# A change to a kernel

A Trainium2 kernel in raw Bass. Each change is traced through the code before it is run; then its result is given, and at the end why.

## The inputs

The reference program's inputs, by name, type and shape:

~~~text
L0_attn_x: float32 [4, 1024, 128]
L0_attn_w_qkv: float32 [384, 128]
L0_attn_b_qkv: float32 [384]
L0_attn_w_lepe: float32 [128, 1, 3]
L0_attn_b_lepe: float32 [128]
L0_ffn_g_shared: float32 [128]
L0_ffn_W1_s: float32 [2, 128, 512]
L0_ffn_b1_s: float32 [2, 512]
L0_ffn_W2_s: float32 [2, 512, 128]
L0_ffn_b2_s: float32 [2, 128]
L0_ffn_g_routed: float32 [128]
L0_ffn_W1_r: float32 [8, 128, 512]
L0_ffn_b1_r: float32 [8, 512]
L0_ffn_W2_r: float32 [8, 512, 128]
L0_ffn_b2_r: float32 [8, 128]
L0_ffn_centroids: float32 [128, 8]
~~~

## The kernel

This version passes the check below. Parts that the changes do not touch are left out, as marked.

~~~python
import concourse.bass as bass
from concourse import mybir
from contextlib import ExitStack
P = 128
C = 128
B, T = 4, 1024
NTOK = B * T
TILES = NTOK // P
BT = T // P
H, D = 16, 8
HG, J = 4, 4
GF = J * D
HID = 512
HT = HID // P
ES, ER = 2, 8
E = ES + ER
CH = 512
NCH = NTOK // CH
CT = CH // P
SCALE = float(D) ** -0.5
LN_EPS = 1e-5
RMS_EPS = 1.1920929e-07
F32 = mybir.dt.float32
F32R = mybir.dt.float32r
ALU = mybir.AluOpType
ACT = mybir.ActivationFunctionType
AX = mybir.AxisListType
def wait_apart(eng, sem, value, passed):
    eng.wait_ge(sem, value)
    eng.sem_inc(passed, 1)
class Chain:
    def __init__(self, eng, sem, base=0, passed=None):
        self.eng, self.sem, self.base, self.n, self.passed = eng, sem, base, 0, passed
    def did(self, ins):
        ins.then_inc(self.sem, 1)
        self.n += 1
        return ins
    def settle(self, apart=False):
        self.eng.wait_ge(self.sem, self.base + self.n)
        if apart:
            self.eng.sem_inc(self.passed, 1)
def prologue(nc, keep, ffn, io, psum):
    QT = BT
    EH = E // 2
    STEPS = 6
    with ExitStack() as ctx:
        def sb(name, shape, dt=F32):
            return ctx.enter_context(nc.sbuf_tensor(name, shape, dt))
        def sem(name):
            return ctx.enter_context(nc.semaphore(name))
# ... lines 51 to 81 left out
        tr_g = psum[5]
        const_in = sem("p_const_in")
        ffn_in = sem("p_ffn_in")
        passed = sem("p_passed")
# ... lines 86 to 116 left out
        def _(sp):
            x_v = io["x"].rearrange("b (t p) c -> b p t c", p=P)
            for i in range(2):
                sp.dma_start(x_q[:, i, :, :], x_v[i, :, :, :]).then_inc(x_in[i], 16)
                if i == 0:
                    sp.dma_start(ident[:, :], io["ident"]).then_inc(const_in, 16)
                    sp.dma_start(gains[:, :], io["gains"]).then_inc(const_in, 16)
                    sp.dma_start(cent[:, :], io["cent"]).then_inc(const_in, 16)
                    sp.dma_start(rank[:, :, :], io["rank"]).then_inc(const_in, 16)
                    sp.dma_start(w2_in[:, :, :], io["w2"][:, 0:EH, :]).then_inc(w2_ld, 16)
            sp.dma_start(w1_in[:, :, :], io["w1"][:, 0:EH, :]).then_inc(w1_ld, 16)
# ... lines 128 to 141 left out
        @block.gpsimd
        def _(pool):
            for h in range(2):
                pool.wait_ge(w2_ld, 16 * (h + 1))
                with pool.Fori(0, EH) as k:
                    whole = w2_in[:, bass.ds(k, 1), :].rearrange("p a n -> p (a n)")
                    hi, lo = (m[:, bass.ds(k + h * EH, 1), :].rearrange("p a n -> p (a n)")
                              for m in (ffn["w2h"], ffn["w2l"]))
                    nc.gpsimd.tensor_copy(hi, whole).then_inc(w2_hi, 1)
                    pool.wait_ge(w2_hi, k + h * EH + 1)
                    nc.gpsimd.tensor_tensor(lo, whole, hi.bitcast(F32), ALU.subtract).then_inc(w2_used, 1)
        @block.vector
        def _(dve):
            dve.sem_inc(xrT_out, 2)
            def batch(b, i, pair):
# ... lines 157 to 183 left out
                for t in range(QT):
                    nc.vector.tensor_scalar(xn_q[i][:, t, :], xb[:, t, :], mv[:, t, 0:1], rstd[:, t:t + 1],
                                            ALU.subtract, ALU.mult).then_inc(xn_ok, 1)
                assert own_steps.n == STEPS
            def low_parts(b):
                for h in range(2):
                    cols = bass.ds(b * T + h * CH, CH)
                    dve.wait_ge(xr_hi, 2 * b + h + 1)
                    nc.vector.tensor_tensor(ffn["xrl"][:, cols], tr_r[h][:, :],
                                            ffn["xrh"][:, cols].bitcast(F32), ALU.subtract).then_inc(xrT_out, 1)
            def first_lows(h):
                for k in range(EH):
                    e = h * EH + k
                    dve.wait_ge(w1_hi, e + 1)
                    nc.vector.scalar_tensor_tensor(ffn["w1l"][:, e, :], w1_in[:, k, :], gains[:, e:e + 1],
                                                   ffn["w1h"][:, e, :].bitcast(F32),
                                                   ALU.mult, ALU.subtract).then_inc(w1_used, 1)
# ... lines 201 to 207 left out
            def wide(m):
                return m.rearrange("p (t a) -> p t a", a=1).broadcast_to([P, TILES, ER])
            r = Chain(dve, route)
            dve.wait_ge(th_ok, 1)
            r.did(nc.vector.tensor_scalar(score[:, :, :], th[:, :, :], 0.5, 0.5, ALU.mult, ALU.add))
            r.settle()
            r.did(nc.vector.reduce_sum(total[:, :], score[:, :, :], axis=AX.X))
            r.settle()
            r.did(nc.vector.reciprocal(rtotal[:, :], total[:, :]))
            for k in range(2):
                src = score if k == 0 else left
                r.did(nc.vector.reduce_max(best[:, :], src[:, :, :], axis=AX.X))
                r.settle()
                r.did(nc.vector.tensor_tensor(hit[:, :, :], src[:, :, :], wide(best[:, :]), ALU.is_ge))
                r.settle()
                r.did(nc.vector.tensor_tensor(hit[:, :, :], hit[:, :, :], rank[:, :, :], ALU.mult))
                r.settle()
                r.did(nc.vector.reduce_max(best[:, :], hit[:, :, :], axis=AX.X))
                r.settle()
                r.did(nc.vector.tensor_tensor(pick[k][:, :, :], hit[:, :, :], wide(best[:, :]), ALU.is_equal))
# ... lines 228 to 240 left out
        def _(act):
            act.sem_inc(xnT_out, 2)
            def first_matrix(k, h):
                e = h * EH + k
                nc.scalar.activation(ffn["w1h"][:, bass.ds(e, 1), :].rearrange("p a n -> p (a n)"), w1_in[:, k, :],
                                     ACT.Copy, scale=gains[:, bass.ds(e, 1)]).then_inc(w1_hi, 1)
            with act.Fori(0, B // 2) as pair:
                for i in range(2):
# ... lines 249 to 254 left out
                    for t in range(QT):
                        act.wait_ge(xn_ok, QT * b + t + 1)
                        nc.scalar.activation(xr_q[i][:, t, :], xn_q[i][:, t, :], ACT.Copy,
                                             scale=rrms[:, t:t + 1]).then_inc(xr_ok, 1)
                    for h in range(2):
                        act.wait_ge(xnT_full, 2 * b + h + 1 + 4)
# ... lines 261 to 266 left out
                    if i == 1:
                        act.wait_ge(w1_ld, 16 * (pair + 1))
                        act.wait_ge(const_in, 64)
                        for k in range(EH):
                            first_matrix(k, pair)
            act.wait_ge(logit_ok, 1)
            nc.scalar.activation(th[:, :, :], logit[:, 0:TILES * ER].rearrange("p (t e) -> p t e", e=ER),
                                 ACT.Tanh, scale=0.5).then_inc(th_ok, 1)
        @block.tensor
        def _(pe):
            pe.wait_ge(const_in, 64)
            pe.sem_inc(xnT_full, 4)
            for b in range(B):
                i = b % 2
                for h in range(2):
                    pe.wait_ge(xn_ok, QT * b + 4 * (h + 1))
                    pe.wait_ge(xnT_out, 2 * b + 2)
                    for k in range(4):
                        last = nc.tensor.transpose(tr_n[h][:, k * P:(k + 1) * P], xn_q[i][:, 4 * h + k, :],
                                                   ident[:, :])
                    last.then_inc(xnT_full, 1)
                for h in range(2):
                    pe.wait_ge(xr_ok, QT * b + 4 * (h + 1))
                    pe.wait_ge(xrT_out, 2 * b + 2)
                    for k in range(4):
                        last = nc.tensor.transpose(tr_r[h][:, k * P:(k + 1) * P], xr_q[i][:, 4 * h + k, :],
                                                   ident[:, :])
                    last.then_inc(xrT_full, 1)
                pe.wait_ge(xnT_out, 2 * b + 4)
                for t in range(b * BT, (b + 1) * BT):
                    last = nc.tensor.matmul(logit[:, t * ER:(t + 1) * ER], xnT[:, t * P:(t + 1) * P], cent[:, :],
                                            start=True, stop=True)
            last.then_inc(logit_ok, 1)
            pe.wait_ge(gate_ok, 1)
            flat = gate[:, :, :].rearrange("p t e -> p (t e)")
            for h in range(2):
                nc.tensor.transpose(tr_g[:, h * P:(h + 1) * P], flat[:, h * P:(h + 1) * P],
                                    ident[:, :]).then_inc(gateT_full, 1)
def experts(nc, keep, ffn, io, psum):
    NQ = E * HT
    NY = 1 + ER
    LAG = 3
    HB = 4
    TAIL_AT, CONV_AT = 10, 22
    with ExitStack() as ctx:
        def sb(name, shape, dt=F32):
            return ctx.enter_context(nc.sbuf_tensor(name, shape, dt))
        def sem(name):
            return ctx.enter_context(nc.semaphore(name))
# ... lines 316 to 356 left out
        block = ctx.enter_context(nc.Block())
        def chunks(eng, body):
            body(0, 0, False)
            with eng.Fori(0, (NCH - 2) // 2) as pair:
                body(pair * 2 + 1, 1, True)
                body(pair * 2 + 2, 0, True)
            body(NCH - 1, 1, True)
        def gate_slot(y):
            return (y - 1) % 2
        @block.sync
        def _(sp):
# ... lines 368 to 370 left out
            def load_x(c):
                sp.dma_start(x_c[:, :, :], x_v[bass.ds(c, 1), :, :, :].rearrange("a p t c -> p (a t) c"))\
                  .then_inc(x_c_in, 16)
            def store_rest(c):
                wait_apart(sp, rest_ok, c + 1, passed)
                sp.dma_start(rest_v[bass.ds(c, 1), :, :, :].rearrange("a p t c -> p (a t) c"), rest[:, :, :])\
                  .then_inc(rest_st, 16)
            def body(c, par, tail):
                for y in range(1, NY):
                    wait_apart(sp, y_out, c * NY + (y if y <= 2 else y + 1), passed)
                    src = gate_v[bass.ds(c, 1), y - 1, :, :]
                    sp.dma_start(gates[gate_slot(y)][:, :].rearrange("p (t n) -> p t n", n=P),
                                 src.broadcast_to([P, CT, P])).then_inc(gates_in[gate_slot(y)], 16)
                    if y == 4 and tail:
                        store_rest(c - 1)
                        load_x(c)
# ... lines 387 to 390 left out
            sp.wait_ge(rest_st, 16 * (NCH + 1))
        @block.tensor
        def _(pe):
            pe.sem_inc(down_ok, HB)
            pe.sem_inc(aux_full, 2)
            def up(c, q):
                e, ht = q // HT, q % HT
                toks = bass.ds(c * CH, CH)
                m = slice(ht * P, (ht + 1) * P)
                bank = hid_ps[q % HB]
                pe.wait_ge(gelu_ok, c * NQ + q + 1)
                nc.tensor.matmul(bank[:, :], ffn["w1h"][:, e, m], ffn["xrh"][:, toks], start=True, stop=False)
                nc.tensor.matmul(bank[:, :], ffn["w1h"][:, e, m], ffn["xrl"][:, toks], start=False, stop=False)
                nc.tensor.matmul(bank[:, :], ffn["w1l"][:, e, m], ffn["xrh"][:, toks], start=False, stop=True)\
                  .then_inc(hid_full, 1)
            def down(c, par, q):
# ... lines 407 to 413 left out
                pe.wait_ge(split_ok, c * NQ + q + 1 + 2)
                nc.tensor.matmul(bank[:, :], ffn["w2h"][:, e, m], hid_hi[q % HB][:, :], start=first, stop=False)
                nc.tensor.matmul(bank[:, :], ffn["w2l"][:, e, m], hid_hi[q % HB][:, :], start=False, stop=False)
                nc.tensor.matmul(bank[:, :], ffn["w2h"][:, e, m], hid_lo[q % HB][:, :], start=False, stop=last)\
                  .then_inc(down_ok, 1)
            def tail_transposes(c):
                pe.wait_ge(tail_ok, c + 1)
                pe.wait_ge(v_ok, 2 * (c // 2) + 2)
                for bank, src in ((aux[0], silu_g), (aux[1], lepe_g)):
                    for t in range(CT):
                        last = nc.tensor.transpose(bank[:, t * P:(t + 1) * P], src[:, t * P:(t + 1) * P], ident[:, :])
                    last.then_inc(aux_full, 1)
            def v_product(b, after):
                pe.wait_ge(silu_out, after)
                pe.wait_ge(rest_ok, after)
                for h in range(2):
                    nc.tensor.matmul(aux[h][:, :], wv[:, :], xnT[:, bass.ds(b * T + h * CH, CH)],
                                     start=True, stop=True).then_inc(v_full, 1)
            def body(c, par, tail):
                for q in range(NQ + LAG):
                    if q < NQ:
                        up(c, q)
                    if q == TAIL_AT and tail:
                        tail_transposes(c - 1)
                    if q == CONV_AT and par == 0:
                        v_product(c // 2, c)
                    if q >= LAG:
                        down(c, par, q - LAG)
# ... lines 442 to 444 left out
        def _(act):
            act.sem_inc(gelu_ok, HB)
            def tanh_part(c, par):
                act.wait_ge(acc_ok, (c + 1) * ER)
                nc.scalar.activation(tanh_g[:, :], acc[par][:, :], ACT.Tanh, scale=0.5).then_inc(tanh_ok, 1)
            def silu_part(c):
                act.wait_ge(aux_full, 2 * c + 1 + 2)
                nc.scalar.activation(silu_t[:, bass.ds(c * CT, CT), :],
                                     aux[0][:, :].rearrange("p (t n) -> p t n", n=P), ACT.Copy).then_inc(silu_out, 1)
# ... lines 454 to 473 left out
        def _(dve):
# ... lines 475 to 481 left out
            def split(c, q):
                dve.wait_ge(gelu_ok, c * NQ + q + 1 + HB)
                dve.wait_ge(down_ok, c * NQ + q + 1)
                nc.vector.tensor_copy(hid_hi[q % HB][:, :], hidden[q % 2][:, :]).then_inc(hi_ok, 1)
                dve.wait_ge(hi_ok, c * NQ + q + 1)
                nc.vector.tensor_tensor(hid_lo[q % HB][:, :], hidden[q % 2][:, :], hid_hi[q % HB][:, :].bitcast(F32),
                                        ALU.subtract).then_inc(split_ok, 1)
            def output(c, par, y):
                dve.wait_ge(down_ok, c * NQ + (ES + y) * HT + HB)
                bank = y_ps[(par + y) % 2]
                if y == 0:
                    nc.vector.scalar_tensor_tensor(acc[par][:, :], bank[:, :], b2s[:, 0:1],
                                                   xnT[:, bass.ds(c * CH, CH)], ALU.add, ALU.add)\
                      .then_inc(y_out, 1)
                    return
                slot = gate_slot(y)
                dve.wait_ge(gates_in[slot], 16 * (ER // 2) * c + 16 * ((y - 1) // 2 + 1))
# ... lines 499 to 502 left out
            def rest_part(c):
                dve.wait_ge(aux_full, 2 * c + 2 + 2)
                dve.wait_ge(x_c_in, 16 * (c + 1))
                dve.wait_ge(rest_st, 16 * (c + 1))
                nc.vector.tensor_tensor(rest[:, :, :], aux[1][:, :].rearrange("p (t n) -> p t n", n=P),
                                        x_c[:, :, :], ALU.add).then_inc(rest_ok, 1)
            def convolve(b, tails):
                dve.wait_ge(v_ok, 2 * b + 2)
                dve.wait_ge(tail_ok, tails)
                nc.vector.tensor_scalar(lepe[:, :], v_pad[:, 1:T + 1], cols[:, 1:2], cols[:, 3:4],
                                        ALU.mult, ALU.add).then_inc(conv_own, 1)
                dve.wait_ge(conv_own, 2 * b + 1)
                nc.vector.scalar_tensor_tensor(lepe[:, :], v_pad[:, 0:T], cols[:, 0:1], lepe[:, :],
                                               ALU.mult, ALU.add).then_inc(conv_own, 1)
                dve.wait_ge(conv_own, 2 * b + 2)
                nc.vector.scalar_tensor_tensor(lepe[:, :], v_pad[:, 2:T + 2], cols[:, 2:3], lepe[:, :],
                                               ALU.mult, ALU.add).then_inc(conv_ok, 1)
            def body(c, par, tail):
                for q in range(NQ):
                    split(c, q)
                    if q == TAIL_AT + 2 and tail:
                        rest_part(c - 1)
                    if q == CONV_AT + 3 and par == 0:
                        convolve(c // 2, c)
                    e, ht = (q - LAG - 1) // HT, (q - LAG - 1) % HT
                    if q > LAG and ht == HT - 1 and e >= ES - 1:
                        output(c, par, e - ES + 1)
                output(c, par, NY - 1)
            chunks(dve, body)
            rest_part(NCH - 1)
        @block.gpsimd
        def _(pool):
            def add(c, par, y):
                pool.wait_ge(y_out, c * NY + y + 1 + 2)
                pool.wait_ge(acc_ok, c * ER + y - 1)
                nc.gpsimd.tensor_tensor(acc[par][:, :], acc[par][:, :], gated[gate_slot(y)][:, :],
                                        ALU.add).then_inc(acc_ok, 1)
            def tail_part(c, par):
                wait_apart(pool, tanh_ok, c + 1, passed)
                own = Chain(pool, pool_own, 2 * c)
                own.did(nc.gpsimd.tensor_scalar(tanh_g[:, :], tanh_g[:, :], 0.5, 0.5, ALU.mult, ALU.add))
                own.settle()
                pool.wait_ge(aux_full, 2 * c + 2)
                own.did(nc.gpsimd.tensor_tensor(silu_g[:, :], acc[par][:, :], tanh_g[:, :], ALU.mult))
                own.settle()
                pool.wait_ge(conv_ok, c // 2 + 2)
                nc.gpsimd.tensor_tensor(lepe_g[:, :], lepe[:, par * CH:(par + 1) * CH], silu_g[:, :],
                                        ALU.mult).then_inc(tail_ok, 1)
            def body(c, par, tail):
                if tail:
                    tail_part(c - 1, 1 - par)
                for y in range(1, NY):
                    add(c, par, y)
            chunks(pool, body)
            tail_part(NCH - 1, 1)
def attention(nc, keep, io, psum):
    N = B * HG
    KT = T // P
    QH = T // CH
    SLOTS = QH * KT * J
    GROUPS = QH * KT
    HALVES = 2 * KT * J
    SB, MB = 3, 3
    W = 3 * GF
    ROWS = 32
    HI0, SECOND, THIRD, SHIFT = 0, D, 2 * D, 3 * D
    FRONT_ROUNDS, ROUNDS = 6, 10
    LEAD = 40
    FRONT_STEPS, POOL_OUT = 12, 1
    POOL_STEPS = FRONT_STEPS + QH * POOL_OUT
    AT_SHIFT1, AT_QKV, AT_K, AT_Q, AT_SHIFT0, AT_LAST_OUT = 29, (13, 17), (45, 49), (53, 57), 61, 7
    with ExitStack() as ctx:
        def sb(name, shape, dt=F32):
            return ctx.enter_context(nc.sbuf_tensor(name, shape, dt))
        def sem(name):
            return ctx.enter_context(nc.semaphore(name))
# ... lines 579 to 593 left out
        q_raw = [sb(f"q_raw{i}", [P, T], F32R) for i in range(2)]
        k_mask = [sb(f"k_mask{i}", [P, J, T], F32R) for i in range(2)]
        q_mask = [sb(f"q_mask{i}", [P, J, T], F32R) for i in range(2)]
        q_sh = [sb(f"q_sh{i}", [P, T], F32R) for i in range(2)]
        neg_half = [sb(f"neg_half{i}", [P, KT, J, 2]) for i in range(2)]
        neg_max = sb("neg_max", [P, KT, J, 1])
        prob = [sb(f"prob{i}", [P, J, CH]) for i in range(2)]
        pv_sb = sb("pv_sb", [P, CH])
        r_sum = sb("r_sum", [P, CT, J, 1])
        attn = [sb(f"attn{i}", [P, CT, J, D]) for i in range(2)]
        rest = [sb(f"rest_a{i}", [P, KT, GF]) for i in range(2)]
        result = [sb(f"result{i}", [P, CT, GF]) for i in range(2)]
        s_ps = psum[0:SB]
        m_ps = psum[SB:SB + MB]
        pv_ps = psum[6]
        bank = psum[7]
        const_in = sem("a_const_in")
        passed = sem("a_passed")
        stage_ok = sem("a_stage_ok")
        v_pad_ok = sem("a_v_pad_ok")
        mask_ok = sem("a_mask_ok")
        dve_own = sem("a_dve_own")
        cur_ok = sem("a_cur_ok")
        round_full = sem("a_round_full")
        round_free = sem("a_round_free")
# ... lines 619 to 625 left out
        max_full = sem("a_max_full")
        max_ok = sem("a_max_ok")
        neg_ok = sem("a_neg_ok")
        shift_hi = sem("a_shift_hi")
# ... lines 630 to 632 left out
        s_full = sem("a_s_full")
        exp_ok = sem("a_exp_ok")
        pv_ok = sem("a_pv_ok")
        pv_out = sem("a_pv_out")
        rsum_ok = sem("a_rsum_ok")
        attn_ok = sem("a_attn_ok")
        res_ok = sem("a_res_ok")
        rest_in = [sem(f"a_rest_in{i}") for i in range(2)]
        res_st = [sem(f"a_res_st{i}") for i in range(2)]
        ident, xnT, silu_t = keep["ident"], keep["xnT"], keep["silu_t"]
        block = ctx.enter_context(nc.Block())
        def items(eng, body):
            for n in (-2, -1, 0):
                body(n, n % 2)
            with eng.Fori(0, (N - 4) // 2) as pair:
                body(pair * 2 + 1, 1)
                body(pair * 2 + 2, 0)
            for n in range(N - 3, N + 1):
                body(n, n % 2)
        def has(n):
            if type(n) is not int:
                return True, True, True
            return 0 <= n < N, 0 <= n + 1 < N, n + 2 < N
        def after(n):
            return type(n) is not int or 1 <= n <= N
        def operands(eng, api, f, par):
            if not (type(f) is int and f < 2):
                wait_apart(eng, pre_ok, 2 * (f - 1), passed)
            api.tensor_copy(x_cur[par][:, :], xnT[:, bass.ds((f // HG) * T, T)]).then_inc(cur_ok, 1)
            api.tensor_copy(w_cur[par][:, :], w_all[:, bass.ds(f % HG, 1), :]
                                  .rearrange("p a n -> p (a n)")).then_inc(cur_ok, 1)
        def front(eng, api, f, par, own):
            eng.wait_ge(exp_f_ok, f + 1)
            wait_apart(eng, pre_ok, 2 * (f + 1), passed)
            qk = pre[:, :, 0:2 * GF]
            flat = feat[:, :, :, :].rearrange("p t j d -> p t (j d)")
            own.did(api.tensor_scalar(flat, qk, 0.0, None, ALU.max))
            own.did(api.tensor_scalar(expd[:, :, :], expd[:, :, :], 1.0, None, ALU.min))
            api.tensor_copy(v_raw[par][:, :, :, :].rearrange("p t j d -> p t (j d)"),
                                  pre[:, :, 2 * GF:W]).then_inc(front_ok, 1)
            own.settle()
            own.did(api.tensor_tensor(flat, flat, expd[:, :, :], ALU.add))
            own.settle()
            cos_w = cosine[:, :, :].rearrange("p t (a d) -> p t a d", a=1).broadcast_to([P, KT, 2 * J, D // 2])
            sin_w = sine[:, :, :].rearrange("p t (a d) -> p t a d", a=1).broadcast_to([P, KT, 2 * J, D // 2])
            even, odd = feat[:, :, :, 0:D:2], feat[:, :, :, 1:D:2]
            for dst, src, table in ((0, even, cos_w), (1, odd, sin_w), (2, even, sin_w), (3, odd, cos_w)):
                own.did(api.tensor_tensor(rope[dst][:, :, :, :], src, table, ALU.mult))
            own.settle()
            own.did(api.tensor_tensor(turned[:, :, :, 0:D:2], rope[0][:, :, :, :], rope[1][:, :, :, :],
                                            ALU.subtract))
            own.did(api.tensor_tensor(turned[:, :, :, 1:D:2], rope[2][:, :, :, :], rope[3][:, :, :, :],
                                            ALU.add))
            own.settle(apart=True)
            if not (type(f) is int and f < 2):
                wait_apart(eng, q_sh_ok, 2 * (f - 1), passed)
            st = stage[par]
            own.did(api.tensor_copy(st[:, :, :, HI0:D].rearrange("p t j d -> p (t j) d"),
                                          turned[:, :, :, :].rearrange("p t j d -> p (t j) d")))
            own.did(api.tensor_copy(st[:, :, 0:J, THIRD:THIRD + D], turned[:, :, 0:J, :]))
            own.did(api.tensor_copy(st[:, :, J:2 * J, SECOND:SECOND + D], turned[:, :, J:2 * J, :]))
            own.settle()
            api.tensor_tensor(st[:, :, 0:J, SECOND:SECOND + D], turned[:, :, 0:J, :],
                                    st[:, :, 0:J, HI0:D].bitcast(F32), ALU.subtract).then_inc(front_ok, 1)
            api.tensor_tensor(st[:, :, J:2 * J, THIRD:THIRD + D], turned[:, :, J:2 * J, :],
                                    st[:, :, J:2 * J, HI0:D].bitcast(F32), ALU.subtract).then_inc(front_ok, 1)
            assert own.n == FRONT_STEPS
        def ahead(n, par, s):
            a, m, f = has(n)
            if s < SLOTS - LEAD:
                return (n, par, s + LEAD) if a else None
            return (n + 1, 1 - par, s + LEAD - SLOTS) if m else None
        def rounds_before(n):
            if type(n) is int and n < 1:
                return sum(len(schedule(i)) for i in range(-2, n))
            if type(n) is not int or n <= N - 2:
                return rounds_before(0) + ROUNDS * n - 1
            return rounds_before(n - 1) + len(schedule(n - 1))
        def schedule(n):
            a, m, f = has(n)
            out = []
            if f:
                out += [(AT_QKV[h], "qkv", h) for h in range(2)]
            if a:
                out += [(AT_SHIFT1, "shift", 1)]
            if a:
                out += [(SLOTS // 2 + 5, "out", 0)]
            if m:
                out += [(AT_SHIFT0, "shift", 0)]
            if f:
                out += [(AT_K[h], "k", h) for h in range(2)] + [(AT_Q[h], "q", h) for h in range(2)]
            if after(n):
                out += [(AT_LAST_OUT, "out", 1)]
            return [(*r, i) for i, r in enumerate(sorted(out, key=lambda r: r[0]))]
        def at(n, slot):
            return [(kind, part, rounds_before(n) + i) for s, kind, part, i in schedule(n) if s == slot]
        @block.sync
        def _(sp):
            for dst, src in ((w_all, "wqkv"), (bias, "bqkv"), (cosine, "cosine"), (sine, "sine")):
                sp.dma_start(dst[:, :, :], io[src]).then_inc(const_in, 16)
            rest_v = io["rest_scratch"].rearrange("(b t p) (g f) -> p b g t f", p=P, t=KT, f=GF)
            out_v = io["out"].rearrange("b (h t p) (g f) -> p b g h t f", p=P, t=CT, f=GF)
            def body(n, par):
# ... lines 736 to 742 left out
                if m:
                    wait_apart(sp, raw_ok, 4 * (n + 2), passed)
                    if a:
                        sp.wait_ge(s_full, SLOTS * n)
                    if type(n) is int and n < 1:
                        sp.wait_ge(mask_ok, 2 if n < 0 else 4)
                    for j in range(J):
                        sp.dma_start(k_mask[1 - par][j * ROWS:(j + 1) * ROWS, j, :].bitcast(F32),
                                     k_raw[1 - par][j * ROWS:(j + 1) * ROWS, :].bitcast(F32)).then_inc(kmask_in[1 - par], 16)
                if after(n):
                    store(n - 1, 1)
                if a:
                    store(n, 0)
                if f:
                    wait_apart(sp, raw_ok, 4 * (n + 3), passed)
                    if a:
                        sp.wait_ge(max_full, HALVES * (n + 1))
                    if type(n) is int and n < 0:
                        sp.wait_ge(mask_ok, 1 if par == 0 else 3)
                    for j in range(J):
                        rows = slice(j * ROWS, j * ROWS + SHIFT)
                        sp.dma_start(q_mask[par][rows, j, :].bitcast(F32),
                                     q_raw[par][rows, :].bitcast(F32)).then_inc(qmask_in[par], 16)
            def store(n, h):
                wait_apart(sp, res_ok, 2 * n + h + 1 + 2, passed)
                dst = out_v[:, bass.ds(n // HG, 1), bass.ds(n % HG, 1), h, :, :]
                sp.dma_start(dst.rearrange("p b g t f -> p (b g t) f"), result[h][:, :, :]).then_inc(res_st[h], 16)
            items(sp, body)
            for h in range(2):
                sp.wait_ge(res_st[h], 16 * (N + 1))
        @block.gpsimd
        def _(pool):
            pool.sem_inc(res_ok, 2)
            for i in range(2):
                pool.sem_inc(res_st[i], 16)
            for i in range(2):
                nc.gpsimd.memset(v_st[i][:, :, :, D:D + 1], 1.0).then_inc(v_pad_ok, 1)
                nc.gpsimd.memset(v_st[i][:, :, :, D + 1:ROWS], 0.0).then_inc(v_pad_ok, 1)
            for mask in (q_mask[0], k_mask[0]):
                nc.gpsimd.memset(mask[:, :, :].bitcast(F32), 0.0).then_inc(mask_ok, 1)
            pool.wait_ge(const_in, 64)
            pool.wait_ge(stage_ok, 4)
            def values(m, par):
                if not (type(m) is int and m < 2):
                    pool.wait_ge(pv_ok, GROUPS * (m - 1) + 2)
                wait_apart(pool, front_ok, 3 * m + 1, passed)
                nc.gpsimd.tensor_copy(v_st[par][:, :, :, 0:D].rearrange("p t j d -> p (t j) d"),
                                      v_raw[par][:, :, :, :].rearrange("p t j d -> p (t j) d")).then_inc(v_st_ok, 1)
            def combine(n, par, h, base):
                own = Chain(pool, pool_own, base, passed)
                pool.wait_ge(attn_ok, 2 * n + h + 1)
                pool.wait_ge(rest_in[par], 16 * (n // 2 + 1))
                if not (type(n) is int and n == 0):
                    pool.wait_ge(res_st[h], 16 * (n + 1))
                a_v = attn[h][:, :, :, :].rearrange("p t j d -> p t (j d)")
                gate = silu_t[:, bass.ds((n // HG) * KT + h * CT, CT), bass.ds((n % HG) * GF, GF)]
                own.did(nc.gpsimd.tensor_tensor(result[h][:, :, :], a_v, gate, ALU.mult))
                own.settle()
                nc.gpsimd.tensor_tensor(result[h][:, :, :], result[h][:, :, :],
                                        rest[par][:, h * CT:(h + 1) * CT, :], ALU.add).then_inc(res_ok, 1)
            def own_front(n):
                return has(n)[2] and not (type(n) is int and n == -2)
            def steps_of(n):
                a, m, f = has(n)
                return POOL_OUT * (after(n) + a) + FRONT_STEPS * own_front(n)
            def steps_before(n):
                if type(n) is int and n < 1:
                    return sum(steps_of(i) for i in range(-2, n))
                if type(n) is not int or n <= N - 2:
                    return steps_before(0) + POOL_STEPS * n - POOL_OUT
                return steps_before(n - 1) + steps_of(n - 1)
            def body(n, par):
                a, m, f = has(n)
                base = steps_before(n)
                if own_front(n):
                    operands(pool, nc.gpsimd, n + 2, par)
                if type(n) is int and n == -1:
                    for mask in (q_mask[1], k_mask[1]):
                        nc.gpsimd.memset(mask[:, :, :].bitcast(F32), 0.0).then_inc(mask_ok, 1)
                if after(n):
                    combine(n - 1, 1 - par, 1, base)
                    base = base + POOL_OUT
                if own_front(n):
                    front(pool, nc.gpsimd, n + 2, par, Chain(pool, pool_own, base, passed))
                    base = base + FRONT_STEPS
                if m:
                    values(n + 1, 1 - par)
                if a:
                    combine(n, par, 0, base)
                    base = base + POOL_OUT
            items(pool, body)
        @block.tensor
        def _(pe):
            pe.wait_ge(stage_ok, 4)
            pe.wait_ge(v_pad_ok, 4)
            pe.sem_inc(pv_ok, 2)
            def score(n, par, s):
                qh, kt, j = s // (KT * J), s // J % KT, s % J
                if s == 0:
                    pe.wait_ge(kmask_in[par], 16 * J * (n // 2 + 1))
                if s in (0, SLOTS // 2):
                    pe.wait_ge(q_sh_ok, 2 * n + qh + 1)
                pe.wait_ge(exp_ok, SLOTS * n + (s + 1 if s else SB))
                nc.tensor.matmul(s_ps[s % SB][:, :], k_mask[par][:, j, kt * P:(kt + 1) * P],
                                 q_sh[par][:, qh * CH:(qh + 1) * CH], start=True, stop=True).then_inc(s_full, 1)
            def weigh(n, par, g):
                kt = g % KT
                if g == 0:
                    pe.wait_ge(v_st_ok, n + 1)
                if kt == 0:
                    pe.wait_ge(pv_out, QH * n + g // KT + 1)
                pe.wait_ge(exp_ok, SLOTS * n + J * (g + 1) + SB)
                for j in range(J):
                    last = nc.tensor.matmul(pv_ps[j * ROWS:(j + 1) * ROWS, :], v_st[par][:, kt, j, :],
                                            prob[g % 2][:, j, :], start=kt == 0, stop=kt == KT - 1)
                last.then_inc(pv_ok, 1)
            def maxima(m, par, k):
                qt, j, kh = k // 2 // J, k // 2 % J, k % 2
                if k == 0:
                    pe.wait_ge(qmask_in[par], 16 * J * (m // 2 + 1))
                    pe.wait_ge(raw_ok, 4 * (m + 1))
                pe.wait_ge(max_ok, HALVES * (m + 2) + (k + 1 if k else MB))
                nc.tensor.matmul(m_ps[k % MB][:, :], q_mask[par][:, j, qt * P:(qt + 1) * P],
                                 k_raw[par][:, kh * CH:(kh + 1) * CH], start=True, stop=True).then_inc(max_full, 1)
            def rounds(n, par, slot):
                for kind, part, r in at(n, slot):
                    if kind == "qkv":
                        pe.wait_ge(cur_ok, 2 * (n + 3))
                    if kind in "kq":
                        pe.wait_ge(front_ok, 3 * (n + 3))
                    if kind == "shift":
                        pe.wait_ge(shift_ok, 2 * (n + (part == 0)) + part + 1)
                    if kind == "out":
                        pe.wait_ge(pv_out, QH * (n - part) + part + 1 + 1)
                    pe.wait_ge(round_free, r + 1)
                    for t in range(CT):
                        tile = part * CT + t
                        if kind == "qkv":
                            last = nc.tensor.matmul(bank[:, t * W:(t + 1) * W], x_cur[par][:, tile * P:(tile + 1) * P],
                                                    w_cur[par][:, :], start=True, stop=True)
                            continue
                        if kind == "out":
                            src = pv_sb[:, t * P:(t + 1) * P]
                        else:
                            st = stage[par if kind != "shift" or part == 1 else 1 - par]
                            heads = slice(J, 2 * J) if kind == "k" else slice(0, J)
                            src = st[:, tile, heads, :].rearrange("p j r -> p (j r)").bitcast(F32)
                        last = nc.tensor.transpose(bank[:, t * P:(t + 1) * P], src, ident[:, :])
                    last.then_inc(round_full, 1)
            def body(n, par):
                a, m, f = has(n)
                for s in range(SLOTS):
                    if a:
                        score(n, par, s)
                    if ahead(n, par, s):
                        maxima(*ahead(n, par, s))
                    if a and s % J == 2 and s > J:
                        weigh(n, par, s // J - 1)
                    if s == 2 and after(n):
                        weigh(n - 1, 1 - par, GROUPS - 1)
                    rounds(n, par, s)
            items(pe, body)
        @block.scalar
        def _(act):
            act.sem_inc(exp_ok, SB)
            def soften(n, par, s):
                qh, kt, j = s // (KT * J), s // J % KT, s % J
                if j == 0:
                    act.wait_ge(pv_ok, GROUPS * n + s // J + 1)
                act.wait_ge(s_full, SLOTS * n + s + 1)
                nc.scalar.activation(prob[s // J % 2][:, j, :], s_ps[s % SB][:, :], ACT.Exp, scale=SCALE)\
                  .then_inc(exp_ok, 1)
            def rounds(n, par, slot):
                for kind, part, r in at(n, slot):
                    if kind == "qkv" and part == 1:
                        act.wait_ge(pre_ok, 2 * (n + 3))
                        nc.scalar.activation(expd[:, :, :], pre[:, :, 0:2 * GF], ACT.Exp).then_inc(exp_f_ok, 1)
                    if kind in ("k", "q", "shift"):
                        act.wait_ge(round_full, r + 1)
                        other = kind == "shift" and part == 0
                        dst = {"k": k_raw, "q": q_raw, "shift": q_sh}[kind][1 - par if other else par]
                        if kind == "k" and has(n)[0]:
                            act.wait_ge(max_full, HALVES * (n + 1))
                            act.wait_ge(kmask_in[par], 16 * J * (n // 2 + 1))
                        if kind == "q" and has(n)[0]:
                            act.wait_ge(qmask_in[par], 16 * J * (n // 2 + 1))
                        nc.scalar.activation(dst[:, part * CH:(part + 1) * CH], bank[:, :], ACT.Copy)\
                          .then_inc(q_sh_ok if kind == "shift" else raw_ok, 1)
                        done = (2 * (n + (part == 0)) + part + 1) if kind == "shift" \
                            else 4 * (n + 2) + 2 * (kind == "q") + part + 1
                        act.wait_ge(q_sh_ok if kind == "shift" else raw_ok, done)
                        act.sem_inc(round_free, 1)
            def body(n, par):
                a, m, f = has(n)
                for s in range(SLOTS):
                    if a:
                        soften(n, par, s)
                    rounds(n, par, s)
            items(act, body)
        @block.vector
        def _(dve):
            dve.sem_inc(max_ok, 2 * HALVES + MB)
            dve.sem_inc(round_free, 1)
            dve.sem_inc(pv_out, 1)
            dve.wait_ge(const_in, 64)
            operands(dve, nc.vector, 0, 0)
            for i in range(2):
                nc.vector.memset(stage[i][:, :, 0:J, SHIFT:ROWS].bitcast(F32), 0.0).then_inc(stage_ok, 1)
                nc.vector.memset(stage[i][:, :, J:2 * J, SHIFT:SHIFT + 2].bitcast(F32), 1.0)
                nc.vector.memset(stage[i][:, :, J:2 * J, SHIFT + 2:ROWS].bitcast(F32), 0.0).then_inc(stage_ok, 1)
            def largest(m, par, k):
                qt, j, kh = k // 2 // J, k // 2 % J, k % 2
                dve.wait_ge(max_full, HALVES * m + k + 1)
                nc.vector.tensor_reduce(out=neg_half[par][:, qt, j, kh:kh + 1], in_=m_ps[k % MB][:, :], axis=AX.X,
                                        op=ALU.max, negate=True)\
                   .then_inc(max_ok, 1)
                if (k + 1) % (HALVES // 2) == 0:
                    h = k // (HALVES // 2)
                    ts = slice(h * CT, (h + 1) * CT)
                    dve.wait_ge(max_ok, HALVES * (m + 2) + k + 1 + MB)
                    nc.vector.tensor_tensor(neg_max[:, ts, :, :], neg_half[par][:, ts, :, 0:1],
                                            neg_half[par][:, ts, :, 1:2], ALU.min).then_inc(neg_ok, 1)
                    dve.wait_ge(neg_ok, 2 * m + h + 1)
                    hi, lo = (stage[par][:, ts, 0:J, SHIFT + i:SHIFT + i + 1] for i in range(2))
                    nc.vector.tensor_copy(hi, neg_max[:, ts, :, :]).then_inc(shift_hi, 1)
                    dve.wait_ge(shift_hi, 2 * m + h + 1)
                    nc.vector.tensor_tensor(lo, neg_max[:, ts, :, :], hi.bitcast(F32), ALU.subtract)\
                      .then_inc(shift_ok, 1)
            def rounds(n, par, slot):
                for kind, part, r in at(n, slot):
                    if kind == "qkv":
                        dve.wait_ge(round_full, r + 1)
                        f = n + 2
                        if part == 0 and not (type(n) is int and n < -1):
                            dve.wait_ge(front_ok, 3 * f)
                        wide = bias[:, bass.ds(f % HG, 1), :].broadcast_to([P, CT, W])
                        nc.vector.tensor_tensor(pre[:, part * CT:(part + 1) * CT, :],
                                                bank[:, 0:CT * W].rearrange("p (t w) -> p t w", w=W),
                                                wide, ALU.add).then_inc(pre_ok, 1)
                        dve.wait_ge(pre_ok, 2 * f + part + 1)
                        dve.sem_inc(round_free, 1)
                    if kind == "out":
                        dve.wait_ge(round_full, r + 1)
                        v = bank[:, :].rearrange("p (t j r) -> p t j r", t=CT, r=ROWS)
                        nc.vector.reciprocal(r_sum[:, :, :, :], v[:, :, :, D:D + 1]).then_inc(rsum_ok, 1)
                        item = n - part
                        dve.wait_ge(rsum_ok, 2 * item + part + 1)
                        dve.wait_ge(res_ok, 2 * (item - 1) + part + 1 + 2)
                        nc.vector.tensor_tensor(attn[part][:, :, :, :], v[:, :, :, 0:D],
                                                r_sum[:, :, :, :].broadcast_to([P, CT, J, D]),
                                                ALU.mult).then_inc(attn_ok, 1)
                        dve.wait_ge(attn_ok, 2 * item + part + 1)
                        dve.sem_inc(round_free, 1)
            def take_values(n, h):
                dve.wait_ge(pv_ok, GROUPS * n + (h + 1) * KT + 2)
                nc.vector.tensor_copy(pv_sb[:, :], pv_ps[:, :]).then_inc(pv_out, 1)
            def body(n, par):
                a, m, f = has(n)
                for s in range(SLOTS):
                    if ahead(n, par, s):
                        largest(*ahead(n, par, s))
                    if a and s == SLOTS // 2 + 2:
                        take_values(n, 0)
                    if s == 3 and after(n):
                        take_values(n - 1, 1)
                    rounds(n, par, s)
                if type(n) is int and n == -2:
                    front(dve, nc.vector, 0, 0, Chain(dve, dve_own, 0, passed))
            items(dve, body)
def build(nc, io):
    with ExitStack() as ctx:
        keep = {
            "ident": ctx.enter_context(nc.sbuf_tensor("ident", [P, P], F32)),
            "xnT": ctx.enter_context(nc.sbuf_tensor("xnT", [P, NTOK], F32)),
            "silu_t": ctx.enter_context(nc.sbuf_tensor("silu_t", [P, TILES, C], F32)),
        }
        io["gate_scratch"] = nc.dram_tensor("gate_scratch", [TILES * ER, P], F32).ap()
        io["rest_scratch"] = nc.dram_tensor("rest_scratch", [NTOK, C], F32).ap()
        with ExitStack() as c2:
            psum = [c2.enter_context(nc.psum_tensor(f"ps{i}", [P, 512], F32)) for i in range(8)]
            ffn = {k: c2.enter_context(nc.sbuf_tensor(k, [P, NTOK], F32R)) for k in ("xrh", "xrl")}
            ffn |= {k: c2.enter_context(nc.sbuf_tensor(k, [P, E, HID], F32R)) for k in ("w1h", "w1l", "w2h", "w2l")}
            small = {"b1": E * HT, "b2": E, "wv": C, "cols": 5}
            ffn |= {k: c2.enter_context(nc.sbuf_tensor(k, [P, n], F32)) for k, n in small.items()}
            prologue(nc, keep, ffn, io, psum)
            experts(nc, keep, ffn, io, psum)
        with ExitStack() as c3:
            psum = [c3.enter_context(nc.psum_tensor(f"pa{i}", [P, 512], F32)) for i in range(8)]
            attention(nc, keep, io, psum)
def kernel(**inputs):
# ... lines 1033 to 1038 left out
    def lay(x):
        return np.ascontiguousarray(x)
    w1 = np.concatenate([a["ffn_W1_s"], a["ffn_W1_r"]])
    w2 = np.concatenate([a["ffn_W2_s"], a["ffn_W2_r"]])
# ... lines 1043 to 1047 left out
    def table(f):
        return lay(f(ang).astype(np.float32).reshape(BT, P, D // 2).transpose(1, 0, 2))
    arrays = {
        "x": lay(a["attn_x"]),
# ... lines 1052 to 1055 left out
        "cent": lay(a["ffn_centroids"]),
        "gains": lay(np.stack([a["ffn_g_shared"]] * ES + [a["ffn_g_routed"]] * ER, axis=1)),
        "w1": lay(w1.transpose(1, 0, 2)),
        "w2": lay(w2.reshape(E, HT, P, C).transpose(2, 0, 1, 3).reshape(P, E, HID)),
# ... lines 1060 to 1062 left out
        "cols": lay(np.concatenate([a["attn_w_lepe"][:, 0, :], a["attn_b_lepe"][:, None],
                                    a["attn_b_qkv"][2 * C:, None]], axis=1)),
        "wqkv": lay(w.transpose(3, 1, 0, 2).reshape(C, HG, 3 * GF)),
        "bqkv": lay(np.broadcast_to(bq.transpose(1, 0, 2).reshape(1, HG, 3 * GF), (P, HG, 3 * GF))),
    }
    nc = bacc.Bacc("TRN2", target_bir_lowering=False, num_devices=1)
    io = {k: nc.dram_tensor(f"in_{k}", v.shape, mybir.dt.from_np(v.dtype), kind="ExternalInput").ap()
          for k, v in arrays.items()}
    io["out"] = nc.dram_tensor("out", (B, T, C), F32, kind="ExternalOutput").ap()
    build(nc, io)
    r = run_bass_kernel_spmd(nc, [{f"in_{k}": v for k, v in arrays.items()}], core_ids=[0])
    return r.results[0]["out"]
~~~

## The check

Each version is built for the chip and then run in the instruction-level simulator with its race detector on. The run must end, and the outputs must be finite and agree with the reference within bounds. A version can fail by a data race, a semaphore race, a deadlock, NaN or inf, wrong values, a read of memory that it has not written, or a refusal by the build. The simulator fills memory that was never written with NaN and refuses most reads of bytes that still belong to an earlier tile.

## Change 1, to the kernel above

~~~diff
--- before.py
+++ after.py
@@ -659,6 +659,7 @@
             if not (type(f) is int and f < 2):
                 wait_apart(eng, pre_ok, 2 * (f - 1), passed)
             api.tensor_copy(x_cur[par][:, :], xnT[:, bass.ds((f // HG) * T, T)]).then_inc(cur_ok, 1)
+            eng.wait_ge(const_in, 64)
             api.tensor_copy(w_cur[par][:, :], w_all[:, bass.ds(f % HG, 1), :]
                                   .rearrange("p a n -> p (a n)")).then_inc(cur_ok, 1)
         def front(eng, api, f, par, own):
@@ -697,6 +698,9 @@
             api.tensor_tensor(st[:, :, J:2 * J, THIRD:THIRD + D], turned[:, :, J:2 * J, :],
                                     st[:, :, J:2 * J, HI0:D].bitcast(F32), ALU.subtract).then_inc(front_ok, 1)
             assert own.n == FRONT_STEPS
+        assert SB == MB == 3 and SLOTS % 3 == 1
+        def turn(par, k):
+            return k + 1 + (par == 0 and k < 2)
         def ahead(n, par, s):
             a, m, f = has(n)
             if s < SLOTS - LEAD:
@@ -780,7 +784,6 @@
                 nc.gpsimd.memset(v_st[i][:, :, :, D + 1:ROWS], 0.0).then_inc(v_pad_ok, 1)
             for mask in (q_mask[0], k_mask[0]):
                 nc.gpsimd.memset(mask[:, :, :].bitcast(F32), 0.0).then_inc(mask_ok, 1)
-            pool.wait_ge(const_in, 64)
             pool.wait_ge(stage_ok, 4)
             def values(m, par):
                 if not (type(m) is int and m < 2):
@@ -842,8 +845,8 @@
                     pe.wait_ge(kmask_in[par], 16 * J * (n // 2 + 1))
                 if s in (0, SLOTS // 2):
                     pe.wait_ge(q_sh_ok, 2 * n + qh + 1)
-                pe.wait_ge(exp_ok, SLOTS * n + (s + 1 if s else SB))
-                nc.tensor.matmul(s_ps[s % SB][:, :], k_mask[par][:, j, kt * P:(kt + 1) * P],
+                pe.wait_ge(exp_ok, SLOTS * n + turn(par, s))
+                nc.tensor.matmul(s_ps[(s + par) % SB][:, :], k_mask[par][:, j, kt * P:(kt + 1) * P],
                                  q_sh[par][:, qh * CH:(qh + 1) * CH], start=True, stop=True).then_inc(s_full, 1)
             def weigh(n, par, g):
                 kt = g % KT
@@ -861,8 +864,8 @@
                 if k == 0:
                     pe.wait_ge(qmask_in[par], 16 * J * (m // 2 + 1))
                     pe.wait_ge(raw_ok, 4 * (m + 1))
-                pe.wait_ge(max_ok, HALVES * (m + 2) + (k + 1 if k else MB))
-                nc.tensor.matmul(m_ps[k % MB][:, :], q_mask[par][:, j, qt * P:(qt + 1) * P],
+                pe.wait_ge(max_ok, HALVES * (m + 2) + turn(par, k))
+                nc.tensor.matmul(m_ps[(k + par) % MB][:, :], q_mask[par][:, j, qt * P:(qt + 1) * P],
                                  k_raw[par][:, kh * CH:(kh + 1) * CH], start=True, stop=True).then_inc(max_full, 1)
             def rounds(n, par, slot):
                 for kind, part, r in at(n, slot):
@@ -910,7 +913,7 @@
                 if j == 0:
                     act.wait_ge(pv_ok, GROUPS * n + s // J + 1)
                 act.wait_ge(s_full, SLOTS * n + s + 1)
-                nc.scalar.activation(prob[s // J % 2][:, j, :], s_ps[s % SB][:, :], ACT.Exp, scale=SCALE)\
+                nc.scalar.activation(prob[s // J % 2][:, j, :], s_ps[(s + par) % SB][:, :], ACT.Exp, scale=SCALE)\
                   .then_inc(exp_ok, 1)
             def rounds(n, par, slot):
                 for kind, part, r in at(n, slot):
@@ -944,16 +947,15 @@
             dve.sem_inc(max_ok, 2 * HALVES + MB)
             dve.sem_inc(round_free, 1)
             dve.sem_inc(pv_out, 1)
-            dve.wait_ge(const_in, 64)
-            operands(dve, nc.vector, 0, 0)
             for i in range(2):
                 nc.vector.memset(stage[i][:, :, 0:J, SHIFT:ROWS].bitcast(F32), 0.0).then_inc(stage_ok, 1)
                 nc.vector.memset(stage[i][:, :, J:2 * J, SHIFT:SHIFT + 2].bitcast(F32), 1.0)
                 nc.vector.memset(stage[i][:, :, J:2 * J, SHIFT + 2:ROWS].bitcast(F32), 0.0).then_inc(stage_ok, 1)
+            operands(dve, nc.vector, 0, 0)
             def largest(m, par, k):
                 qt, j, kh = k // 2 // J, k // 2 % J, k % 2
                 dve.wait_ge(max_full, HALVES * m + k + 1)
-                nc.vector.tensor_reduce(out=neg_half[par][:, qt, j, kh:kh + 1], in_=m_ps[k % MB][:, :], axis=AX.X,
+                nc.vector.tensor_reduce(out=neg_half[par][:, qt, j, kh:kh + 1], in_=m_ps[(k + par) % MB][:, :], axis=AX.X,
                                         op=ALU.max, negate=True)\
                    .then_inc(max_ok, 1)
                 if (k + 1) % (HALVES // 2) == 0:
~~~

### Trace

1. Hunks, in order.
- `operands`: adds `eng.wait_ge(const_in, 64)` between the `x_cur` copy and the `w_cur` copy, for DVE (f=0) and Pool (f≥1).
- New assert and `turn(par, k)`, used for thresholds on `exp_ok` and `max_ok`.
- Pool preamble: the `const_in` wait is removed; `stage_ok >= 4` stays.
- PE `score` and `maxima`: banks become `(s + par) % SB` and `(k + par) % MB`, thresholds use `turn`.
- ACT `soften` and DVE `largest`: matching bank index.
- DVE preamble: the `const_in` wait is removed, and `operands(dve, nc.vector, 0, 0)` moves from before the `stage` memsets to after them.

2. Constants. KT = 8, QH = 2 and J = 4, so SLOTS = 64 and HALVES = 64, and 64 % 3 = 1. The assert holds. `turn` yields a plain int, because `par` and `k` are Python ints even inside `Fori`. It takes values 2, 3, 3, 4 for par 0 and 1, 2, 3, 4 for par 1.

3. Are the score banks free when rewritten? `exp_ok` starts at 3, so soften (n-1, s') brings it to 64n + s' - 60.
- Item n of par 1: s=0 uses bank 1, last used by s'=61 of the par 0 item. That exp gives 64n+1, and the wait asks for 64n+1. s=1 uses bank 2 (s'=62), 64n+2 against 64n+2. s=2 uses bank 0 (s'=63), 64n+3 against 64n+3.
- Item n of par 0: the previous item had par 1, so s'=61, 62, 63 sat in banks 2, 0, 1. s=0 in bank 0 needs 64n+2 and asks 64n+2. s=1 in bank 1 needs 64n+3 and asks that. s=2 in bank 2 needs 64n+1 and asks 64n+3.
- s=3 reuses the bank of s=0 in both cases, needing 64n+4 and asking 64n+4. s=63 asks 64n+64, the completion of s=60.
- n=0: thresholds 2, 3, 3 are met by the initial 3.

The bank rotation for scores is exact.

4. Maxima. `max_ok` starts at 131. The first call is m=0, par 0, at n=-1, s=24: threshold 128+2, then 131, 131, then 132, which `largest` k=0 supplies. From item to item the arithmetic is that of step 3. `ahead` hands PE and DVE the same `par`, and the `Fori` bodies keep the parity of n (1..12, then 13 with par 1). Every new threshold is at most the one PE had already passed at that point in the old code, so no new stall arises. Readers and writers name the same bank.

5. Does anything else lean on the old, stronger wait at s=0? `prob` reuse waits on `pv_ok`; `weigh` waits on its own `exp_ok` value; `pv_ps` reuse waits on `pv_out`; bank 7 goes by `round_free`. None of these lines changed.

6. Constants on DVE and Pool. `w_all` is read after the wait inside `operands`. `bias` is read in DVE `rounds`, later on that queue. `cosine` and `sine` are read in `front`: on DVE after f=0's operands, on Pool after f=1's operands in the same body. All four DMAs are covered by 64. The `x_cur` copies read only `xnT`, filled by an earlier block.

7. What did the old position of DVE's `operands` order? Formerly the two copies came before the memsets that raise `stage_ok` to 4. The Trainium skill's TensorE page describes the VectorE queue as strict FIFO, and those memsets also carry the increments Pool waits on. So `pool.wait_ge(stage_ok, 4)` placed Pool after both of DVE's `cur_ok` increments. Now the memsets come first, and `stage_ok` = 4 says nothing about the copies.

8. When does Pool first increment `cur_ok`? At n=-2, `own_front` is false; `m`, `a` and `after` are false too, so Pool's body emits nothing. At n=-1, `own_front(-1)` is true and `operands(pool, nc.gpsimd, 1, 1)` is called. The guard `if not (type(f) is int and f < 2)` skips the `pre_ok` wait because f=1. Its first instruction is the `x_cur[1]` copy with `.then_inc(cur_ok, 1)`, with no `const_in` wait before it.

9. Who waits? PE at n=-2, slot 13, round "qkv": `pe.wait_ge(cur_ok, 2 * (n + 3))`, threshold 2. `round_free >= 1` is met by DVE's initial increment; `stage_ok` and `v_pad_ok` are met by memsets. The intended two increments are DVE's `x_cur[0]` and `w_cur[0]`. Four increments can now contribute: DVE x, DVE w, Pool x, Pool w.

Sequence permitted: DVE copies `x_cur[0]` (cur_ok=1) and stops at `const_in`; Pool passes `stage_ok`, copies `x_cur[1]` (cur_ok=2). PE proceeds and reads `w_cur[par]` with par=0, which nothing has written.

10. Does another line close this? Pool's memsets of `v_st`, and those of `q_mask[0]` and `k_mask[0]` with 4096 fp32 elements per partition each, make it likely that Pool arrives late, after the small constant DMAs. That is timing, not ordering. Even with `const_in` already at 64, Pool's two increments are unordered with DVE's pair, and either source can satisfy threshold 2. The new `const_in` wait orders nothing between the two engines. The finding stands.

11. Later `cur_ok` values: PE at n=-1 waits for 4, which needs all four. f=2 on Pool waits `pre_ok >= 2`, raised after PE's first qkv matmuls. Only the first wait is ambiguous.

12. Weighing. The bank rotation is sound, and the constants are read late enough. The fault is the lost ordering between DVE's and Pool's first `cur_ok` increments, present on every schedule as an unordered pair of increments against PE's wait for 2. The consequent unordered read of `w_cur[0]` is secondary, and uninitialised data would need slow constant DMAs. The race detector should therefore object to the semaphore first.

Verdict before the run: it fails with a semaphore race (chance of passing: 6 in 100).

### Result

The version failed with a semaphore race.

~~~text
SemaphoreRace: PE (I-5555) waits for semaphore $160 a_cur_ok >= 2, which can be met by DVE (I-10102) (incremented it to 1), Pool (I-5104) (incremented it to 2) and also by Pool (I-5104) (incremented it to 2), Pool (I-5106) (incremented it to 4): on hardware the wait may pass after either.
~~~

## Trying a fix

Steps 7 to 9 found it: PE (I-5555) waits for `cur_ok >= 2`, which DVE (I-10102) followed by Pool (I-5104), or Pool's I-5104 and I-5106 alone, can meet. Pool must wait for DVE's pair; one preamble wait also keeps the early `stage` memsets.

~~~diff
--- before.py
+++ after.py
@@ -786,4 +786,5 @@
                 nc.gpsimd.memset(mask[:, :, :].bitcast(F32), 0.0).then_inc(mask_ok, 1)
             pool.wait_ge(stage_ok, 4)
+            pool.wait_ge(cur_ok, 2)
             def values(m, par):
                 if not (type(m) is int and m < 2):
~~~

Pool's first `cur_ok` increment now follows both DVE increments, so PE's wait for 2 cannot be filled by Pool. Pool's own increments come after its new wait and cannot feed it. DVE's pair needs only `const_in`, so no cycle of waits arises. The counts stay the same. What remains is a fault that the message hid, perhaps in the bank rotation, whose printed thresholds match the last readers of each bank. Chance of passing: 91 in 100.

The patched version passed the check.

The run confirms that `pool.wait_ge(cur_ok, 2)` cures the semaphore race with the bank rotation in place; the patched version was not run on a chip. It gives up one overlap: Pool's `x_cur[1]` copy can no longer precede `const_in`, since DVE's second copy waits for it. The forecast's "thresholds match" is not exact: for par 0, s=2 asks 64n+3 where 64n+1 would do.

## Why change 1 failed

The deciding rule comes from the message: a wait that different increments can meet is refused. In the passing kernel, DVE's copies stood before the memsets that raise `stage_ok`, and Pool waited for those memsets, so its copies came after DVE's pair. Nothing else ordered the two.

A chip could be harmed (not run): PE may read `w_cur[0]` before DVE's copy, which waits for `const_in`, has written it.

The trace in hindsight. The forecast was right, by the true cause. Steps 7 to 9 decided it, and they hold. Recounted: 64n+s'-60, `max_ok` at 131, first maxima at s=24 with threshold 130, `Fori` items 1 to 12. Step 3's "exact" is loose in one place, where par 0's s=2 asks for more than its bank needs. One clause of step 12 goes too far: unwritten data in `w_cur[0]` would not need slow constant DMAs, since with `const_in` at 64 Pool's own pair can meet the wait before DVE's `w_cur[0]` copy. The result bears out step 10: Pool's long memsets are no ordering for the checker. Step 11's "Only the first wait is ambiguous" is too narrow: at n=-2 PE waits for `cur_ok` to reach 2 twice, at slots 13 and 17, and the second wait comes before PE's wait on `round_free`, so the same mixes can meet it; the patch's wait covers both. The secondary unordered read of `w_cur[0]` is closed in the patched version by the same new wait. That version keeps the bank rotation and passes, in line with steps 3 and 4. No deciding step rested on left-out lines.

To carry over. When instructions move past the increments another engine waits on, list what that wait also ordered by queue position, and check whether a semaphore shared by both engines can now reach its first threshold from the wrong mix of increments.
